# GNN gather: part of the row gathering moved from the Pool queue to SP, with the x2, x and row-table transfers moved from SP to ACT

A Trainium2 kernel in raw Bass, reviewed for correctness before it was run.

## The reference

~~~python
import numpy as np
import jax
import jax.numpy as jnp
def _softmax(x, axis=-1):
    return jax.nn.softmax(x, axis=axis)
def _gelu(x):
    return jax.nn.gelu(x, approximate=True)
def _silu(x):
    return jax.nn.silu(x)
def _sigmoid(x):
    return jax.nn.sigmoid(x)
def _layernorm(x, axis=-1, eps=1e-05):
    m = jnp.mean(x, axis=axis, keepdims=True)
    v = jnp.var(x, axis=axis, keepdims=True)
    return (x - m) / jnp.sqrt(v + eps)
def _scatter_add(tgt, idx, src, axis=0):
    return tgt.at[idx].add(src)
def _segment_sum(src, seg, n):
    return jax.ops.segment_sum(src, seg, n)
kernel_name = 'mk_gnn_ffn_d1_gnn_r8_90a7f8'
def setup_inputs(seed: int=0):
    np.random.seed(seed)
    _w = jnp.asarray
    def _rec_inputs():
        import jax
        import jax.numpy as jnp
        _gk = jax.random.key(seed)
        x = -0.0002117 + 1 * jax.random.normal(jax.random.fold_in(_gk, 1), (12500, 256), jnp.float32)
        _s = jax.random.randint(jax.random.fold_in(_gk, 2), (100000,), 0, 12500, jnp.int32)
        _d = jax.random.randint(jax.random.fold_in(_gk, 3), (100000,), 0, 12500, jnp.int32)
        _loop = jnp.arange(12500, dtype=jnp.int32)
        src = jnp.concatenate([_s, _d, _loop])
        dst = jnp.concatenate([_d, _s, _loop])
        _o = jnp.argsort(dst, stable=True)
        src = src[_o]
        dst = dst[_o]
        edge_weight = jax.random.uniform(jax.random.fold_in(_gk, 12), (212500,), jnp.float32, 0.0, 1)
        return (x, src, dst, edge_weight)
    x, src, dst, edge_weight = _rec_inputs()
    def _L0_gnn_setup():
        import jax, jax.numpy as jnp
        import numpy as np
        N_NODES = 12500
        N_EDGES = 400000
        IN_FEATS = 256
        OUT_FEATS = 256
        key = jax.random.key(seed)
        k1, k2, k3, k4, k5, k6 = jax.random.split(key, 6)
        features = jax.random.normal(k1, (N_NODES, IN_FEATS), dtype=jnp.float32)
        edge_src = jax.random.randint(k2, (N_EDGES,), 0, N_NODES, dtype=jnp.int64)
        edge_dst = jnp.sort(jax.random.randint(k3, (N_EDGES,), 0, N_NODES, dtype=jnp.int64))
        edge_weight = jax.random.uniform(k4, (N_EDGES,), dtype=jnp.float32)
        bound = 1.0 / np.sqrt(IN_FEATS)
        W = jax.random.uniform(k5, (OUT_FEATS, IN_FEATS), dtype=jnp.float32, minval=-bound, maxval=bound)
        b = jax.random.uniform(k6, (OUT_FEATS,), dtype=jnp.float32, minval=-bound, maxval=bound)
        return {'features': features, 'edge_src': edge_src, 'edge_dst': edge_dst, 'edge_weight': edge_weight, 'W': W, 'b': b}
    _L0_gnn_all = _L0_gnn_setup()
    _L0_gnn_in = {k: v for k, v in _L0_gnn_all.items() if k in ('W', 'b')}
    del _L0_gnn_all
    def _L0_ffn_setup():
        import jax, jax.numpy as jnp
        import numpy as np
        C = 256
        HID = 1024
        E = 8
        TEMP = 1.0
        key = jax.random.key(seed)
        ks = jax.random.split(key, 7)
        x = jax.random.normal(ks[0], (8, 2048, C), dtype=jnp.float32)
        W1 = jax.random.normal(ks[1], (C, HID), dtype=jnp.float32) * 0.02
        b1 = jnp.zeros((HID,), dtype=jnp.float32)
        Wg = jax.random.normal(ks[2], (HID, E), dtype=jnp.float32) * 0.02
        bg = jnp.zeros((E,), dtype=jnp.float32)
        Wd = jax.random.normal(ks[3], (E, HID, C), dtype=jnp.float32) * 0.02
        bd = jnp.zeros((E, C), dtype=jnp.float32)
        return {'x': x, 'W1': W1, 'b1': b1, 'Wg': Wg, 'bg': bg, 'Wd': Wd, 'bd': bd}
    _L0_ffn_all = _L0_ffn_setup()
    _L0_ffn_in = {k: v for k, v in _L0_ffn_all.items() if k in ('W1', 'b1', 'Wg', 'bg', 'Wd', 'bd')}
    del _L0_ffn_all
    return {'x': x, 'src': src, 'dst': dst, 'edge_weight': edge_weight, 'L0_gnn_W': _L0_gnn_in['W'], 'L0_gnn_b': _L0_gnn_in['b'], 'L0_ffn_W1': _L0_ffn_in['W1'], 'L0_ffn_b1': _L0_ffn_in['b1'], 'L0_ffn_Wg': _L0_ffn_in['Wg'], 'L0_ffn_bg': _L0_ffn_in['bg'], 'L0_ffn_Wd': _L0_ffn_in['Wd'], 'L0_ffn_bd': _L0_ffn_in['bd']}
def reference(x, src, dst, edge_weight, L0_gnn_W, L0_gnn_b, L0_ffn_W1, L0_ffn_b1, L0_ffn_Wg, L0_ffn_bg, L0_ffn_Wd, L0_ffn_bd):
    import jax
    import jax.numpy as jnp
    def _L0_gnn_ref(features, edge_src, edge_dst, edge_weight, W, b):
        import jax, jax.numpy as jnp
        import numpy as np
        N_NODES = 12500
        N_EDGES = 400000
        IN_FEATS = 256
        OUT_FEATS = 256
        msgs = features[edge_src] * edge_weight[:, None]
        agg = jax.ops.segment_sum(msgs, edge_dst, num_segments=N_NODES, indices_are_sorted=True)
        return jnp.einsum('ni,oi->no', agg, W) + b
    def _L0_ffn_ref(x, W1, b1, Wg, bg, Wd, bd):
        import jax, jax.numpy as jnp
        import numpy as np
        C = 256
        HID = 1024
        E = 8
        TEMP = 1.0
        orig_shape = x.shape
        xf = x.reshape(-1, orig_shape[-1])
        H = jax.nn.gelu(xf @ W1 + b1, approximate=False)
        probs = jax.nn.softmax((H @ Wg + bg) / TEMP, axis=-1)
        assign = jnp.argmax(probs, axis=-1)
        out = jnp.zeros_like(xf)
        for e in range(Wd.shape[0]):
            y = H @ Wd[e] + bd[e]
            sel = (assign == e)[:, None]
            out = out + jnp.where(sel, probs[:, e:e + 1] * y, 0.0)
        return out.reshape(orig_shape)
    x = x + _L0_gnn_ref(_layernorm(x, axis=-1), src, dst, edge_weight, L0_gnn_W, L0_gnn_b)
    x = x + _L0_ffn_ref(_layernorm(x, axis=-1)[None], L0_ffn_W1, L0_ffn_b1, L0_ffn_Wg, L0_ffn_bg, L0_ffn_Wd, L0_ffn_bd)[0]
    return x
_drawn_inputs = setup_inputs
def setup_inputs(seed=0):
    import zlib
    import numpy as np
    out = dict(_drawn_inputs(seed))
    spreads = {'L0_ffn_b1': (0.0, 0.8), 'L0_ffn_bg': (0.0, 0.667), 'L0_ffn_bd': (0.0, 0.8)}
    factors = {'L0_ffn_W1': 4.502, 'L0_ffn_Wg': 4.807, 'L0_ffn_Wd': 5.504}
    for name, (base, spread) in spreads.items():
        noise = np.random.default_rng([zlib.crc32(name.encode()), seed]).standard_normal(out[name].shape)
        drawn = base * np.exp(spread * noise) if base else spread * noise
        out[name] = jnp.asarray(drawn.astype(out[name].dtype))
    for name, factor in factors.items():
        out[name] = (out[name] * factor).astype(out[name].dtype)
    return out
~~~

## The kernel before

This version passed the check below.

Parts that the change does not touch are left out, as marked.

~~~python
from contextlib import ExitStack
import concourse.bass as bass
from concourse import mybir
F32 = mybir.dt.float32
I32 = mybir.dt.int32
ALU = mybir.AluOpType
ACT = mybir.ActivationFunctionType
AX = mybir.AxisListType
DVE = mybir.EngineType.DVE
PE = mybir.EngineType.PE
P = 128
N = 12500
C = 256
KC = C // P
HID = 1024
HC = HID // P
E = 8
EPS = 1e-5
GROUP = 512
QB = GROUP // P
NF = -(-N // GROUP)
NODES = NF * GROUP
NB = NODES // P
EDGES = 212500
STEP_TILES = 16
NG = -(-EDGES // (P * STEP_TILES))
SECTIONS = 3
OCT = 8
OCTS = STEP_TILES // OCT
SPAN = 80
LANES = 32
COVER = 2
HALF_LANES = LANES // 2
TILES = NG * STEP_TILES
TABLE = TILES + STEP_TILES
STEPS = NG + NF
SLOT = GROUP + P
NS = 1 << (2 + -(-STEP_TILES * P // GROUP) - 1).bit_length()
ACC0 = STEP_TILES
MM0 = SECTIONS * STEP_TILES
GATE_COLS = LANES
ROW = C + HID + E
LOGITS = C + HID
LN_ROWS = 10
LN_CHUNKS = NB // LN_ROWS
NT = (N + E * (P - 1)) // P
RING2 = 4
ROUNDS = NT // RING2
REACH = GROUP // P + 1
LIST_COLS = E * REACH
LIST_WIDTH = -(-N // P) + REACH + 1
IOTA = max(P, STEPS, NB, NT)
PAD_ROW = N + (-N) % 64
RSQRT_MAGIC = float(0x5F3759DF)
RSQRT_LINKS = 13
FFN_LINKS = 8 + RSQRT_LINKS
LIST_LINKS = 15
class Ticker:
    def __init__(self, eng, sem, base, between=None):
        self.eng, self.sem, self.base, self.n, self.between = eng, sem, base, 0, between
    def __call__(self, ins):
        self.n += 1
        ins.then_inc(self.sem, 1)
        if self.between:
            self.between()
        self.eng.wait_ge(self.sem, self.base + self.n)
def build(nc, x, srcT, dstT, wT, gnn_WT, gnn_b, W1, b1T, Wg, bg, Wd, bd, out):
    assert PAD_ROW + P <= NODES and NB % LN_ROWS == 0
    ctx = ExitStack()
    with ctx:
        def sb(name, shape, dt=F32):
            return ctx.enter_context(nc.sbuf_tensor(name, shape, dt))
        def psum(name, shape=(P, 512), dt=F32):
            return ctx.enter_context(nc.psum_tensor(name, list(shape), dt))
        def sem(name):
            return ctx.enter_context(nc.semaphore(name))
        xn_dram = nc.dram_tensor("xn_table", (NODES, C), F32, kind="Internal").ap()
        row_dram = nc.dram_tensor("row_table", (NODES, ROW), F32, kind="Internal").ap()
        big = sb("big", [P, NB * C])
        ln_rows = big[:, :].rearrange("p (r c) -> p r c", c=C)
        xring = big[:, 0:SECTIONS * STEP_TILES * C].rearrange("p (t c) -> p t c", c=C)
        agg0 = SECTIONS * STEP_TILES * C
        agg = big[:, agg0:agg0 + KC * NS * SLOT].rearrange("p (k n) -> p k n", k=KC)
        wd = big[:, 0:E * HC * C].rearrange("p (a c) -> p a c", c=C)
        after_wd = E * HC * C
        bd_bc = big[:, after_wd:after_wd + E * C]
        after_wd = max(after_wd + E * C, agg0 + KC * NS * SLOT)
        slot_at = after_wd + 2 * QB * C + GROUP
        assert slot_at + QB * P <= NB * C
        xg, xn2 = (big[:, after_wd + a * QB * C:after_wd + (a + 1) * QB * C].rearrange("p (q c) -> p q c", c=C)
                   for a in range(2))
        gate_parts = big[:, after_wd + 2 * QB * C:slot_at]
        slot_oh = big[:, slot_at:slot_at + QB * P].rearrange("p (q n) -> p q n", n=P)
        src_i = sb("src_i", [P, TABLE], I32)
        w_f = sb("w_f", [P, TABLE])
        rel_f = sb("rel_f", [P, TABLE])
        shift_f = sb("shift_f", [P, TILES // OCT])
        off_i = sb("off_i", [1, TILES], I32)
        octs_i = sb("octs_i", [1, NG, 2 + OCTS], I32)
        steps_i = sb("steps_i", [P, STEPS, 6], I32)
        stage = sb("stage", [P, SECTIONS, STEP_TILES], I32)
        parts = sb("parts", [P, OCTS, C])
        sel = parts[:, :, :].rearrange("p a b -> p (a b)").rearrange("p (s n) -> p s n", n=P)
        place = sb("place", [P, OCTS, SPAN])
        iota2 = sb("iota2", [P, 2, LANES])
        selv = sb("sel_narrow", [P, SECTIONS * STEP_TILES * LANES])
        wt = sb("wt", [P, KC, C])
        w1 = sb("w1", [P, KC, HID])
# ... lines 109 to 116 left out
        upper = sb("upper", [P, P])
        iota_i = sb("iota_i", [P, IOTA], I32)
        iota = sb("iota", [P, IOTA])
        part_i = sb("part_i", [P, 1], I32)
        part = sb("part", [P, 1])
        hidT = sb("hidT", [P, HC, GROUP])
        rows = sb("rows", [P, QB, ROW])
        aggs = sb("aggs", [P, KC, GROUP])
        xn2T = sb("xn2T", [P, KC, GROUP])
        stats = sb("stats", [P, 2 * LN_ROWS, 6])
        meanvar = sb("meanvar", [P, NB, 2])
# ... lines 128 to 132 left out
        count = sb("count", [P, E])
        full_i = sb("full_i", [P, E], I32)
        column0 = sb("column0", [P, E])
        e_rank = sb("e_rank", [P, E])
# ... lines 137 to 142 left out
        col_oh = sb("col_oh", [P, QB, LIST_COLS])
        perm_i = rel_f[:, 0:NT].bitcast(I32)
        texp_i = rel_f[:, NT:3 * NT].bitcast(I32).rearrange("p (t a) -> p t a", a=2)
        scr = hidT[:, :, :].rearrange("p a b -> p (a b)")
        scr2 = rows[:, :, :].rearrange("p a b -> p (a b)")
        dst_i = scr[:, 0:TABLE].bitcast(I32)
        base_i = scr[:, TABLE:2 * TABLE].bitcast(I32)
        base_f = scr2[:, 0:TILES]
        rem_i = scr2[0:1, TILES:2 * TILES].bitcast(I32)
        slot_i = scr2[0:1, 2 * TILES:3 * TILES].bitcast(I32)
        slot_f = scr2[:, 2 * TILES:3 * TILES]
        sel_narrow = selv[:, :].rearrange("p (s n) -> p s n", n=LANES)
        step_masks = selv[:, 0:2 * STEPS + 2 * NG]
        span_tile, span_oct = (xn2T[:, a, 0:NG] for a in range(2))
        u = [selv[:, a * STEPS:(a + 1) * STEPS] for a in range(7)]
        small = xn2T[:, :, :].rearrange("p a b -> p (a b)")
        e_mod, e_pad, e_cum, e_start = (small[:, a * E:(a + 1) * E] for a in range(4))
        first_i = small[:, 4 * E:5 * E].bitcast(I32)
        part1 = small[:, P:P + 1]
        tile0, owner, empty, node = (small[:, 2 * P + a * P:2 * P + a * P + NT] for a in range(4))
        merged = gate_parts[:, 0:NT + LIST_WIDTH]
        list_rank = slice(2 * GATE_COLS, 2 * GATE_COLS + QB * E)
# ... lines 165 to 173 left out
        s_ln_stat = sem("ln_stat")
        s_ln_coef = sem("ln_coef")
        s_ln_applied = sem("ln_applied")
        s_xn_stored = sem("xn_stored")
        s_edges = sem("edges_loaded")
        s_src = sem("sources_loaded")
        s_weights = sem("weights_loaded")
        s_pool_c = sem("pool_consts")
        s_tab = sem("tables_dve")
        s_masks = sem("step_masks_ready")
        s_tabs = sem("tables_ready")
        s_onehot = sem("expert_onehot_ready")
        s_pos = sem("positions_ready")
        s_cnt_mm = sem("count_matmul")
        s_staged = sem("staged")
        s_pass = sem("pool_waits_passed")
        s_pass_dve = sem("dve_waits_passed")
        s_gath = [sem(f"gathered{h}") for h in range(SECTIONS)]
        s_sel = sem("sel_ready")
        s_edge_mm = sem("edge_matmul_done")
        s_narrow_eq = sem("narrow_onehots")
        s_narrow = sem("narrow_sels_ready")
        s_parts = sem("parts_ready")
        s_placed = sem("parts_placed")
        s_acc = sem("accumulated")
        s_aggs = sem("aggs_ready")
        s_ffn = sem("ffn_dve")
        s_z = sem("z_done")
        s_xg = sem("xg_loaded")
        s_x2_st = sem("x2_stored")
        s_lg = sem("logits_ready")
        s_xn2 = sem("xn2_ready")
        s_xt = sem("xn2T_transposed")
        s_xtc = sem("xn2T_copied")
        s_h = sem("hidden_matmul_done")
        s_gelu = sem("gelu_done")
        s_tr = sem("hidden_transposed")
# ... lines 211 to 213 left out
        s_g = sem("gate_done")
        s_rows = sem("rows_ready")
        s_rows_free = sem("rows_free")
        s_rows_st = sem("rows_stored")
        s_wd = sem("wd_loaded")
        s_bd = sem("bd_loaded")
# ... lines 220 to 226 left out
        s_r2free = sem("routed_row_free")
        s_st2 = sem("routed_staged")
        s_g2 = [sem(f"routed_gathered{i}") for i in range(RING2)]
        s_t2 = sem("routed_transposed")
        s_c2 = sem("routed_copied")
        s_y2 = sem("routed_product")
        s_o2 = sem("routed_out_ready")
        s_n2 = sem("routed_negmax")
        s_e2 = sem("routed_expsum")
        s_d2 = sem("routed_prob")
        s_tl = sem("routed_product_read")
        s_st = [sem(f"routed_stored{i}") for i in range(RING2)]
        grow = [rows[:, i, :] for i in range(RING2)]
        hT2 = [hidT[:, i * 2:i * 2 + 2, :].rearrange("p a b -> p (a b)").rearrange("p (c s) -> p c s", c=HC)
               for i in range(RING2)]
        ybuf = [xg[:, i, :] for i in range(RING2)]
        tbuf = [xn2[:, i, :] for i in range(RING2)]
        st_in = stage[:, 0, 0:RING2]
        st_out = sb("st_out", [P, RING2], I32)
        negmax = sb("negmax", [P, RING2])
        expv = sb("expv", [P, RING2, E])
        esum = sb("esum", [P, RING2])
        prob = sb("prob", [P, RING2])
        psT2 = [psA, psH, psE, [psG, psR]]
        psY2 = [psT2[i][0][:, 0:C] for i in range(RING2)]
        def load_values(ap, engine, top):
            return nc.values_load_multi_w_load_instructions(ap, engines=(engine,), min_val=0, max_val=top)[1]
        def step_field(load, k, a, b, engine, top):
            return load(steps_i[0:1, bass.ds(k, 1), a:b].rearrange("a b c -> a (b c)"), engine, top)
        def load_columns(ap, engine, top):
            return nc.values_load_multi_w_load_instructions(
                ap, engines=(engine,), min_val=0, max_val=top,
                skip_runtime_bounds_check_because="columns and kinds are worked out within their bounds")[1]
        block = ctx.enter_context(nc.Block())
        @block.sync
        def _(sp):
            xr = x.rearrange("(p r) c -> p r c", p=P)
            for c in range(LN_CHUNKS):
                sp.dma_start(ln_rows[:, c * LN_ROWS:(c + 1) * LN_ROWS, :],
                             xr[:, c * LN_ROWS:(c + 1) * LN_ROWS, :]).then_inc(s_ln_load[c], 16)
            sp.dma_start(src_i[:, :], srcT[:, :]).then_inc(s_src, 16)
            sp.dma_start(dst_i, dstT[:, :]).then_inc(s_edges, 16)
            sp.dma_start(base_i, dstT[0, :].partition_broadcast(P)).then_inc(s_edges, 16)
            xnr = xn_dram.rearrange("(p r) c -> p r c", p=P)
            for c in range(LN_CHUNKS):
                sp.wait_ge(s_ln_applied, (c + 1) * LN_ROWS)
                sp.dma_start(xnr[:, c * LN_ROWS:(c + 1) * LN_ROWS, :],
                             ln_rows[:, c * LN_ROWS:(c + 1) * LN_ROWS, :]).then_inc(s_xn_stored, 16)
            sp.dma_start(w_f[:, :], wT[:, :]).then_inc(s_weights, 16)
            sp.dma_start(wt[:, :, :], gnn_WT.rearrange("(k p) o -> p k o", p=P)).then_inc(s_weights, 16)
            sp.dma_start(w1[:, :, :], W1.rearrange("(k p) h -> p k h", p=P)).then_inc(s_weights, 16)
            sp.dma_start(wg[:, :, :], Wg.rearrange("(c p) e -> p c e", p=P)).then_inc(s_weights, 16)
            sp.dma_start(b1[:, :], b1T[:, :]).then_inc(s_weights, 16)
            sp.dma_start(gnn_b_bc[:, :], gnn_b.partition_broadcast(P)).then_inc(s_weights, 16)
            sp.dma_start(bg_bc[:, :], bg.partition_broadcast(P)).then_inc(s_weights, 16)
            sp.sem_inc(s_rows_free, 1)
            sp.wait_ge(s_xn_stored, 16 * LN_CHUNKS)
            sp.dma_start(xg[:, :, :], x[0:GROUP, :].rearrange("(q p) c -> p q c", p=P)).then_inc(s_xg, 16)
            def store_x2(f):
                sp.wait_ge(s_xn2, f + 1)
                sp.dma_start(row_dram[bass.ds(f * GROUP, GROUP), 0:C].rearrange("(q p) c -> p q c", p=P),
                             xg[:, :, :]).then_inc(s_x2_st, 16)
                sp.wait_ge(s_x2_st, f * 16 + 16)
            def load_x(f):
                sp.dma_start(xg[:, :, :], x[bass.ds(f * GROUP, GROUP), :]
                             .rearrange("(q p) c -> p q c", p=P)).then_inc(s_xg, 16)
            def store_rows(f):
                sp.wait_ge(s_rows, f + 1)
                sp.dma_start(row_dram[bass.ds(f * GROUP, GROUP), C:ROW].rearrange("(q p) c -> p q c", p=P),
                             rows[:, :, C:ROW]).then_inc(s_rows_st, 16)
                sp.wait_ge(s_rows_st, f * 16 + 16)
                sp.sem_inc(s_rows_free, 1)
            store_x2(0)
            load_x(1)
            with sp.Fori(0, NF - 2) as f:
                store_x2(f + 1)
                load_x(f + 2)
                store_rows(f)
            store_x2(NF - 1)
            store_rows(NF - 2)
            sp.wait_ge(s_edge_mm, TILES + MM0)
            sp.wait_ge(s_ffn, (NF - 1) * FFN_LINKS + 2)
            for e in range(E):
                sp.dma_start(wd[:, e * HC:(e + 1) * HC, :],
                             Wd[e].rearrange("(c p) o -> p c o", p=P)).then_inc(s_wd, 16)
            sp.dma_start(bd_bc, bd.rearrange("e c -> (e c)").partition_broadcast(P)).then_inc(s_bd, 16)
            store_rows(NF - 1)
        @block.gpsimd
        def _(pool):
            nc.gpsimd.memset(ones[:, :], 1.0).then_inc(s_pool_c, 1)
            nc.gpsimd.iota(iota_i[:, :], [[1, IOTA]], base=0, channel_multiplier=0).then_inc(s_pool_c, 1)
            nc.gpsimd.iota(part_i[:, :], [[0, 1]], base=0, channel_multiplier=1).then_inc(s_pool_c, 1)
            pool.wait_ge(s_pool_c, 3)
            nc.gpsimd.affine_select(out=ident[:, :], in_=ones[:, :], compare_op=ALU.is_equal, fill=0.0,
                                    base=0, pattern=[[-1, P]], channel_multiplier=1).then_inc(s_pool_c, 1)
            nc.gpsimd.affine_select(out=upper[:, :], in_=ones[:, :], compare_op=ALU.is_gt, fill=0.0,
                                    base=0, pattern=[[1, P]], channel_multiplier=-1).then_inc(s_pool_c, 1)
            pool.wait_ge(s_src, 16)
            pool.wait_ge(s_xn_stored, 16 * LN_CHUNKS)
            def gather_section(g):
                h = g % SECTIONS
                for j in range(STEP_TILES):
                    if j % (STEP_TILES // 2) == 0:
                        pool.wait_ge(s_edge_mm, g * STEP_TILES + STEP_TILES // 2 + j)
                    nc.gpsimd.indirect_dma_start(
                        out=xring[:, h * STEP_TILES + j, :], out_offset=None, in_=xn_dram[:, :],
                        in_offset=bass.IndirectOffsetOnAxis(
                            ap=src_i[:, g * STEP_TILES + j:g * STEP_TILES + j + 1], axis=0)
                    ).then_inc(s_gath[h], 16)
            for g in range(NG):
                gather_section(g)
            def gather_routed(t, i):
                pool.wait_ge(s_r2free, t + 1)
                pool.sem_inc(s_pass, 1)
                nc.gpsimd.tensor_copy(st_in[:, i:i + 1], perm_i[:, bass.ds(t, 1)]).then_inc(s_st2, 1)
                pool.wait_ge(s_st2, t + 1)
                pool.sem_inc(s_pass, 1)
                nc.gpsimd.indirect_dma_start(
                    out=grow[i], out_offset=None, in_=row_dram[:, :],
                    in_offset=bass.IndirectOffsetOnAxis(ap=st_in[:, i:i + 1], axis=0)).then_inc(s_g2[i], 16)
            def scatter_routed(t, i):
                pool.wait_ge(s_o2, t + 1)
                pool.sem_inc(s_pass, 1)
                nc.gpsimd.indirect_dma_start(
                    out=out[:, :], out_offset=bass.IndirectOffsetOnAxis(ap=st_out[:, i:i + 1], axis=0),
                    in_=ybuf[i], in_offset=None, bounds_check=N - 1, oob_is_err=False).then_inc(s_st[i], 16)
            pool.wait_ge(s_perm, 1)
            pool.wait_ge(s_rows_free, NF + 1)
            for i in range(RING2):
                gather_routed(i, i)
            with pool.Fori(0, ROUNDS - 1) as r:
                for i in range(RING2):
                    gather_routed(r * RING2 + RING2 + i, i)
# ... lines 360 to 367 left out
        def _(act):
            for c in range(LN_CHUNKS):
                act.wait_ge(s_ln_coef, c + 1)
                with act.Fori(0, 2) as r2:
                    for j in range(LN_ROWS // 2):
                        r = bass.ds(r2 * (LN_ROWS // 2) + c * LN_ROWS + j, 1)
                        nc.scalar.activation(ln_rows[:, r, :], ln_rows[:, r, :], ACT.Identity, bias=nmr[:, r],
                                             scale=rstd[:, r]).then_inc(s_ln_applied, 1)
            act.wait_ge(s_weights, 16 * 7)
            def copy_xn2T(f):
                for k in range(KC):
                    act.wait_ge(s_xt, f * KC + k + 1)
                    nc.scalar.activation(xn2T[:, k, :], psH[k][:, :], ACT.Identity).then_inc(s_xtc, 1)
            def hidden(f):
                for c in range(HC):
                    act.wait_ge(s_h, f * HC + c + 1)
                    nc.scalar.activation(hidT[:, c, :], psH[c % 2][:, :], ACT.Gelu,
                                         bias=b1[:, c:c + 1]).then_inc(s_gelu, 1)
                act.wait_ge(s_gp, f + 1)
                nc.scalar.activation(gate_parts[:, :], psG[:, :], ACT.Identity).then_inc(s_gc, 1)
            copy_xn2T(0)
            with act.Fori(0, NF - 1) as f:
                hidden(f)
                copy_xn2T(f + 1)
            hidden(NF - 1)
            def routed_act(t, i):
                for k in range(2):
                    act.wait_ge(s_t2, t * 2 + k + 1)
                    nc.scalar.activation(hT2[i][:, k * 4:k * 4 + 4, :],
                                         psT2[i][k][:, :].rearrange("p (c s) -> p c s", c=4),
                                         ACT.Identity).then_inc(s_c2, 1)
                act.wait_ge(s_n2, t + 1)
                nc.scalar.activation(expv[:, i, :], grow[i][:, LOGITS:ROW], ACT.Exp,
                                     bias=negmax[:, i:i + 1], accum_out=esum[:, i:i + 1]).then_inc(s_e2, 1)
            with act.Fori(0, ROUNDS) as r:
                for i in range(RING2):
                    routed_act(r * RING2 + i, i)
            for t in range(ROUNDS * RING2, NT):
                routed_act(t, t % RING2)
        @block.tensor
        def _(pe):
            pe.sem_inc(s_edge_mm, MM0)
            pe.wait_ge(s_pool_c, 5)
            pe.wait_ge(s_masks, 1)
            nc.tensor.matmul(psG[:, 0:2 * STEPS + 2 * NG], ones[:, :], step_masks,
                             start=True, stop=True).then_inc(s_cnt_mm, 1)
            pe.wait_ge(s_weights, 16 * 7)
            pe.wait_ge(s_tabs, 1)
            def gather_step(g, h):
                pe.wait_ge(s_gath[h], (g + (SECTIONS - h)) * STEP_TILES * 16 // SECTIONS)
                wide, = load_columns(octs_i[0:1, bass.ds(g, 1), 0:1].rearrange("a b c -> a (b c)"), PE, 1)
                with pe.If(wide == 0):
                    pe.wait_ge(s_narrow, g + 1)
                    for o in range(OCTS):
                        for odd in range(2):
                            for j in range(OCT // 2):
                                t = h * STEP_TILES + o * OCT + 2 * j + odd
                                mm = nc.tensor.matmul(psQ[j * LANES:(j + 1) * LANES, o * C:(o + 1) * C],
                                                      sel_narrow[:, t, :], xring[:, t, :],
                                                      start=(odd == 0), stop=(odd == 1))
                    mm.then_inc(s_edge_mm, STEP_TILES)
                    for _ in range(COVER):
                        nc.tensor.matmul(psW[:, :], ident[:, :], w1[:, 0, 0:512], start=True, stop=True)
                    pe.wait_ge(s_parts, g + 1)
                    for o in range(OCTS):
                        for k in range(KC):
                            at = (o * KC + k) * SPAN
                            mm = nc.tensor.matmul(psW[:, at:at + SPAN], parts[:, o, k * P:(k + 1) * P],
                                                  place[:, o, :], start=True, stop=True)
                    mm.then_inc(s_placed, 1)
                with pe.If(wide == 1):
                    for j in range(STEP_TILES):
                        n = g * STEP_TILES + j
                        pe.wait_ge(s_sel, n + 1)
                        pe.wait_ge(s_acc, n + ACC0 - 1)
                        for k in range(KC):
                            mm = nc.tensor.matmul(psE[j % 2][:, k * P:(k + 1) * P],
                                                  xring[:, h * STEP_TILES + j, k * P:(k + 1) * P],
                                                  sel[:, j % 2, :], start=True, stop=True)
                        mm.then_inc(s_edge_mm, 1)
                    pe.sem_inc(s_placed, 1)
            def rank_list(b):
                pe.wait_ge(s_chosen, b + 1)
# ... lines 451 to 474 left out
            def transpose_xn2(f):
                pe.wait_ge(s_xn2, f + 1)
                for k in range(KC):
                    for q in range(QB):
                        mm = nc.tensor.transpose(psH[k][:, q * P:(q + 1) * P],
                                                 xn2[:, q, k * P:(k + 1) * P], ident[:, :])
                    mm.then_inc(s_xt, 1)
            def hidden(f, following=None):
                rank_list(f)
                pe.wait_ge(s_xtc, f * KC + KC)
# ... lines 485 to 500 left out
                if following is not None:
                    pe.wait_ge(s_xn2, f + 2)
                else:
                    pe.wait_ge(s_ev, f * (2 * QB))
# ... lines 505 to 517 left out
                mm.then_inc(s_g, 1)
            with pe.Fori(0, STEPS) as k:
                kind, n = step_field(load_values, k, 0, 2, PE, NG)
                for h in range(SECTIONS):
                    with pe.If(kind == h):
                        gather_step(n.with_bounds(min_val=0, max_val=NG - 1), h)
                with pe.If(kind == SECTIONS):
                    before = n.with_bounds(min_val=0, max_val=NF - 2)
                    hidden(before, before + 1)
                    transpose_xn2(before + 1)
                with pe.If(kind == SECTIONS + 1):
                    messages(0)
                    transpose_xn2(0)
            hidden(NF - 1)
            rank_list(NF)
            extend_list(NF)
            def transposes(t3, i):
                pe.wait_ge(s_g2[i], t3 * 16 + 16)
# ... lines 536 to 541 left out
            def product(t, i):
                e8 = pe.value_load(texp_i[0:1, bass.ds(t, 1), 0:1].rearrange("a b c -> a (b c)"),
                                   min_val=0, max_val=(E - 1) * HC)
                pe.wait_ge(s_c2, t * 2 + 2)
# ... lines 546 to 561 left out
        def _(dve):
# ... lines 563 to 740 left out
            def gather_step(g):
# ... lines 742 to 744 left out
                with dve.If(wide == 0):
# ... lines 746 to 751 left out
                    nc.vector.tensor_tensor(
                        place[:, :, :], iota[:, 0:SPAN].unsqueeze(1).to_broadcast([P, OCTS, SPAN]),
                        shift_f[:, bass.ds(g * OCTS, OCTS)].unsqueeze(2).to_broadcast([P, OCTS, SPAN]),
                        ALU.is_equal)
                    dve.wait_ge(s_edge_mm, g * STEP_TILES + STEP_TILES + MM0)
                    nc.vector.tensor_copy(parts[:, :, :], psQ[:, :].rearrange("p (o c) -> p o c", c=C)).then_inc(s_parts, 1)
                    narrow_onehots(g + 1, start)
# ... lines 759 to 763 left out
                with dve.If(wide == 1):
                    with dve.Fori(0, STEP_TILES // 2) as r:
                        for i in range(2):
                            n = g * STEP_TILES + r * 2 + i
                            nc.vector.tensor_scalar(sel[:, i, :], iota[:, 0:P], rel_f[:, bass.ds(n, 1)],
                                                    w_f[:, bass.ds(n, 1)], ALU.is_equal, ALU.mult).then_inc(s_sel, 1)
                            off, = load_columns(off_i[0:1, bass.ds(n, 1)], DVE, (NS - 1) * SLOT + GROUP - 1)
                            dve.wait_ge(s_edge_mm, n + 1 + MM0)
                            dve.wait_ge(s_acc, n + ACC0)
                            dve.sem_inc(s_pass_dve, 1)
# ... lines 774 to 846 left out
            def normalize(link, f):
                dve.wait_ge(s_z, f + 1)
                dve.wait_ge(s_xg, f * 16 + 16)
                x2 = xg[:, :, :]
                for a in range(2):
# ... lines 852 to 861 left out
                for q in range(QB):
                    o = nc.vector.tensor_scalar(xn2[:, q, :], x2[:, q, :], meanvar[:, q, 0:1],
                                                rstd[:, q:q + 1], ALU.subtract, ALU.mult)
                o.then_inc(s_xn2, 1)
            def second_part(tie, f):
                dve.wait_ge(s_rows_free, f + 1)
                dve.sem_inc(s_pass_dve, 1)
                for i in range(2 * QB):
                    half, q = i // QB, i % QB
                    dve.wait_ge(s_tr, f * (2 * QB) + i + 1)
                    nc.vector.tensor_copy(rows[:, q, C + half * 512:C + (half + 1) * 512],
                                          psA[i % 2][:, :]).then_inc(s_ev, 1)
                dve.wait_ge(s_g, f + 1)
                lg = rows[:, :, LOGITS:ROW]
                nc.vector.tensor_tensor(lg, psE[0][:, 0:QB * E].rearrange("p (q e) -> p q e", e=E),
                                        bg_bc[:, :].unsqueeze(1).to_broadcast([P, QB, E]), ALU.add
                                        ).then_inc(s_lg, 1)
                dve.wait_ge(s_lg, f + 1)
                dve.wait_ge(s_ev, f * (2 * QB) + 2 * QB)
                dve.sem_inc(s_rows, 1)
                choose(tie, f)
            with dve.Fori(0, STEPS) as k:
                kind, n = step_field(load_values, k, 0, 2, DVE, NG)
                with dve.If(kind >= SECTIONS):
                    g, f = step_field(load_values, k, 2, 4, DVE, NG)
                    slot, spill = step_field(load_columns, k, 4, 6, DVE, NS * SLOT)
                    f = f.with_bounds(min_val=0, max_val=NF - 1)
                    slot = slot.with_bounds(min_val=0, max_val=(NS - 1) * SLOT)
                    spill = spill.with_bounds(min_val=0, max_val=(NS - 1) * SLOT + GROUP)
                    link = Ticker(dve, s_ffn, f * FFN_LINKS)
                    take_sums(link, f, g, slot, spill)
                    normalize(link, f)
                    assert link.n == FFN_LINKS, link.n
                with dve.If(kind == SECTIONS):
                    before = n.with_bounds(min_val=0, max_val=NF - 2)
                    tie = Ticker(dve, s_rt, before * LIST_LINKS)
                    rank_choices(tie, before)
                    add_to_lists(tie, before)
                    second_part(tie, before)
                    assert tie.n == LIST_LINKS, tie.n
                with dve.If(kind < SECTIONS):
                    gather_step(n.with_bounds(min_val=0, max_val=NG - 1))
            tie = Ticker(dve, s_rt, (NF - 1) * LIST_LINKS)
            rank_choices(tie, NF - 1)
            add_to_lists(tie, NF - 1)
            second_part(tie, NF - 1)
            rank_choices(tie, NF)
            add_to_lists(tie, NF)
            route = Ticker(dve, s_rt, (NF - 1) * LIST_LINKS + tie.n)
            nc.vector.tensor_scalar(part1, part[:, :], float(PAD_ROW + 1), None, ALU.add)
            e_int = e_mod.bitcast(I32)
            route(nc.vector.tensor_scalar(e_int, count[:, :], float(P - 1), None, ALU.add))
            route(nc.vector.tensor_scalar(e_int, e_int, ~(P - 1) & 0xFFFF, None, ALU.bitwise_and))
# ... lines 915 to 917 left out
            route(nc.vector.tensor_scalar(first_i, e_start, 1.0 / P, None, ALU.mult))
            firsts = load_columns(first_i[0:1, :], DVE, NT)
            for e in range(E):
                route(nc.vector.tensor_copy(merged[:, bass.ds(firsts[e], LIST_WIDTH)], lists[:, e, :]))
            route(nc.vector.tensor_scalar(tile0, iota[:, 0:NT], float(P), None, ALU.mult))
            route(nc.vector.tensor_scalar(owner, tile0, e_start[:, 1:2], None, ALU.is_ge))
# ... lines 924 to 930 left out
            route(nc.vector.tensor_scalar(empty, empty, 1.0, None, ALU.add))
            route(nc.vector.scalar_tensor_tensor(out=node, in0=empty, scalar=part1, in1=node_of,
                                                 op0=ALU.mult, op1=ALU.add))
            nc.vector.tensor_scalar(perm_i[:, :], node, -1.0, None, ALU.add).then_inc(s_perm, 1)
            dve.wait_ge(s_perm, 1)
            dve.wait_ge(s_bd, 16)
            dve.sem_inc(s_r2free, RING2)
            def row_max(t3, i):
                dve.wait_ge(s_g2[i], t3 * 16 + 16)
                nc.vector.tensor_reduce(negmax[:, i:i + 1], grow[i][:, LOGITS:ROW], AX.X, ALU.max,
                                        negate=True).then_inc(s_n2, 1)
            def routed_tile(t, t3, i, first, last):
# ... lines 943 to 945 left out
                nc.vector.reciprocal(prob[:, i:i + 1], esum[:, i:i + 1]).then_inc(s_d2, 1)
                e256 = dve.value_load(texp_i[0:1, bass.ds(t, 1), 1:2].rearrange("a b c -> a (b c)"),
                                      min_val=0, max_val=(E - 1) * C)
                if not first:
                    dve.wait_ge(s_st[i], t3 * 16)
                nc.vector.tensor_copy(st_out[:, i:i + 1], perm_i[:, bass.ds(t, 1)])
                dve.wait_ge(s_y2, t + 1)
                nc.vector.tensor_tensor(tbuf[i], psY2[i], bd_bc[:, bass.ds(e256, C)], ALU.add).then_inc(s_tl, 1)
                dve.wait_ge(s_tl, t + 1)
                dve.wait_ge(s_d2, t + 1)
# ... lines 956 to 958 left out
                dve.wait_ge(s_o2, t + 1)
                dve.sem_inc(s_r2free, 1)
            row_max(0, 0)
            for i in range(RING2):
                routed_tile(i, 0, i, True, False)
            with dve.Fori(1, ROUNDS - 1) as r:
                for i in range(RING2):
                    routed_tile(r * RING2 + i, r, i, False, False)
            for t in range((ROUNDS - 1) * RING2, NT):
                routed_tile(t, t // RING2, t % RING2, False, t == NT - 1)
def kernel(**inputs):
    import numpy as np
    import concourse.bacc as bacc
    from concourse.bass_utils import run_bass_kernel_spmd as run
    def edges(name, fill):
        a = np.ascontiguousarray(inputs[name])
        full = np.full((TABLE * P,), fill, a.dtype)
        full[:EDGES] = a
        return np.ascontiguousarray(full.reshape(TABLE, P).T)
    gate = np.zeros((HID, GATE_COLS), np.float32)
    gate[:, :E] = inputs["L0_ffn_Wg"]
    x = np.zeros((NODES, C), np.float32)
    x[:N] = inputs["x"]
    arrays = {
        "x": x,
        "srcT": edges("src", 0),
        "dstT": edges("dst", N - 1),
        "wT": edges("edge_weight", 0),
        "gnn_WT": np.ascontiguousarray(np.asarray(inputs["L0_gnn_W"]).T),
        "gnn_b": np.ascontiguousarray(inputs["L0_gnn_b"]),
        "W1": np.ascontiguousarray(inputs["L0_ffn_W1"]),
        "b1T": np.ascontiguousarray(np.asarray(inputs["L0_ffn_b1"]).reshape(HC, P).T),
        "Wg": gate,
        "bg": np.ascontiguousarray(inputs["L0_ffn_bg"]),
        "Wd": np.ascontiguousarray(inputs["L0_ffn_Wd"]),
        "bd": np.ascontiguousarray(inputs["L0_ffn_bd"]),
    }
    nc = bacc.Bacc("TRN2", target_bir_lowering=False, num_devices=1)
    feeds, args = {}, []
    for name, a in arrays.items():
        feeds[f"in_{name}"] = a
        args.append(nc.dram_tensor(f"in_{name}", a.shape, mybir.dt.from_np(a.dtype), kind="ExternalInput").ap())
    args.append(nc.dram_tensor("out_0", (N, C), F32, kind="ExternalOutput").ap())
    build(nc, *args)
    r = run(nc, [feeds], core_ids=[0])
    return r.results[0]["out_0"]
~~~

## The change

Every ninth section, the last of its sixteen edge tiles is no longer fetched by a Pool indirect gather. SP reads that tile's 128 source indices into registers, copies the rows one by one from `xn_dram` into a DRAM staging tile, and loads the tile into its ring slot once the slot is free. To leave SP free for this, storing x2, loading the next x group and storing the hidden rows move into ACT's instruction stream between its activations. The aim is to relieve the Pool queue, which paces the edge phase, without changing any value computed.

~~~diff
--- before.py
+++ after.py
@@ -7,8 +7,9 @@
 ACT = mybir.ActivationFunctionType
 AX = mybir.AxisListType
 DVE = mybir.EngineType.DVE
 PE = mybir.EngineType.PE
+SP = mybir.EngineType.SP
 P = 128
 N = 12500
 C = 256
 KC = C // P
@@ -32,13 +33,18 @@
 COVER = 2
 HALF_LANES = LANES // 2
 TILES = NG * STEP_TILES
 TABLE = TILES + STEP_TILES
+CYCLE = 9
+ROW_SECTION = 6
+ROW_TILES = -(-(NG - ROW_SECTION) // CYCLE)
+ROWS_AT_ONCE = 8
 STEPS = NG + NF
 SLOT = GROUP + P
 NS = 1 << (2 + -(-STEP_TILES * P // GROUP) - 1).bit_length()
 ACC0 = STEP_TILES
 MM0 = SECTIONS * STEP_TILES
+ROW_SLOT_FREE = (ROW_SECTION + 1) * STEP_TILES
 GATE_COLS = LANES
 ROW = C + HID + E
 LOGITS = C + HID
 LN_ROWS = 10
@@ -63,9 +69,9 @@
         ins.then_inc(self.sem, 1)
         if self.between:
             self.between()
         self.eng.wait_ge(self.sem, self.base + self.n)
-def build(nc, x, srcT, dstT, wT, gnn_WT, gnn_b, W1, b1T, Wg, bg, Wd, bd, out):
+def build(nc, x, srcT, srcR, dstT, wT, gnn_WT, gnn_b, W1, b1T, Wg, bg, Wd, bd, out):
     assert PAD_ROW + P <= NODES and NB % LN_ROWS == 0
     ctx = ExitStack()
     with ctx:
         def sb(name, shape, dt=F32):
@@ -74,8 +80,9 @@
             return ctx.enter_context(nc.psum_tensor(name, list(shape), dt))
         def sem(name):
             return ctx.enter_context(nc.semaphore(name))
         xn_dram = nc.dram_tensor("xn_table", (NODES, C), F32, kind="Internal").ap()
+        tile_dram = nc.dram_tensor("row_tiles", (ROW_TILES * P, C), F32, kind="Internal").ap()
         row_dram = nc.dram_tensor("row_table", (NODES, ROW), F32, kind="Internal").ap()
         big = sb("big", [P, NB * C])
         ln_rows = big[:, :].rearrange("p (r c) -> p r c", c=C)
         xring = big[:, 0:SECTIONS * STEP_TILES * C].rearrange("p (t c) -> p t c", c=C)
@@ -188,8 +195,12 @@
         s_staged = sem("staged")
         s_pass = sem("pool_waits_passed")
         s_pass_dve = sem("dve_waits_passed")
         s_gath = [sem(f"gathered{h}") for h in range(SECTIONS)]
+        s_row_src = sem("row_sources_loaded")
+        s_pass_sp = sem("sp_waits_passed")
+        s_row = [sem(f"rows_landed{a}") for a in range(ROWS_AT_ONCE)]
+        s_row_tile = sem("row_tile_ready")
         s_sel = sem("sel_ready")
         s_edge_mm = sem("edge_matmul_done")
         s_narrow_eq = sem("narrow_onehots")
         s_narrow = sem("narrow_sels_ready")
@@ -241,8 +252,9 @@
                for i in range(RING2)]
         ybuf = [xg[:, i, :] for i in range(RING2)]
         tbuf = [xn2[:, i, :] for i in range(RING2)]
         st_in = stage[:, 0, 0:RING2]
+        row_src = sb("row_src", [1, P], I32)
         st_out = sb("st_out", [P, RING2], I32)
         negmax = sb("negmax", [P, RING2])
         expv = sb("expv", [P, RING2, E])
         esum = sb("esum", [P, RING2])
@@ -278,40 +290,33 @@
             sp.dma_start(wg[:, :, :], Wg.rearrange("(c p) e -> p c e", p=P)).then_inc(s_weights, 16)
             sp.dma_start(b1[:, :], b1T[:, :]).then_inc(s_weights, 16)
             sp.dma_start(gnn_b_bc[:, :], gnn_b.partition_broadcast(P)).then_inc(s_weights, 16)
             sp.dma_start(bg_bc[:, :], bg.partition_broadcast(P)).then_inc(s_weights, 16)
-            sp.sem_inc(s_rows_free, 1)
             sp.wait_ge(s_xn_stored, 16 * LN_CHUNKS)
             sp.dma_start(xg[:, :, :], x[0:GROUP, :].rearrange("(q p) c -> p q c", p=P)).then_inc(s_xg, 16)
-            def store_x2(f):
-                sp.wait_ge(s_xn2, f + 1)
-                sp.dma_start(row_dram[bass.ds(f * GROUP, GROUP), 0:C].rearrange("(q p) c -> p q c", p=P),
-                             xg[:, :, :]).then_inc(s_x2_st, 16)
-                sp.wait_ge(s_x2_st, f * 16 + 16)
-            def load_x(f):
-                sp.dma_start(xg[:, :, :], x[bass.ds(f * GROUP, GROUP), :]
-                             .rearrange("(q p) c -> p q c", p=P)).then_inc(s_xg, 16)
-            def store_rows(f):
-                sp.wait_ge(s_rows, f + 1)
-                sp.dma_start(row_dram[bass.ds(f * GROUP, GROUP), C:ROW].rearrange("(q p) c -> p q c", p=P),
-                             rows[:, :, C:ROW]).then_inc(s_rows_st, 16)
-                sp.wait_ge(s_rows_st, f * 16 + 16)
-                sp.sem_inc(s_rows_free, 1)
-            store_x2(0)
-            load_x(1)
-            with sp.Fori(0, NF - 2) as f:
-                store_x2(f + 1)
-                load_x(f + 2)
-                store_rows(f)
-            store_x2(NF - 1)
-            store_rows(NF - 2)
+            sp.sem_inc(s_row_tile, 1)
+            with sp.Fori(0, ROW_TILES) as t:
+                sp.dma_start(row_src[0:1, :], srcR[bass.ds(t * (CYCLE * STEP_TILES) + ROW_SECTION * STEP_TILES + STEP_TILES - 1, 1), :]
+                             ).then_inc(s_row_src, 16)
+                sp.wait_ge(s_row_src, t * 16 + 16)
+                sp.sem_inc(s_pass_sp, 1)
+                with sp.Fori(0, P // ROWS_AT_ONCE) as p8:
+                    node = load_columns(row_src[0:1, bass.ds(p8 * ROWS_AT_ONCE, ROWS_AT_ONCE)], SP, N - 1)
+                    for a in range(ROWS_AT_ONCE):
+                        sp.dma_start(tile_dram[bass.ds(t * P + p8 * ROWS_AT_ONCE + a, 1), :],
+                                     xn_dram[bass.ds(node[a], 1), :]).then_inc(s_row[a], 16)
+                for a in range(ROWS_AT_ONCE):
+                    sp.wait_ge(s_row[a], t * (16 * P // ROWS_AT_ONCE) + 16 * P // ROWS_AT_ONCE)
+                sp.sem_inc(s_pass_sp, 1)
+                sp.wait_ge(s_edge_mm, t * (CYCLE * STEP_TILES) + ROW_SLOT_FREE)
+                sp.sem_inc(s_pass_sp, 1)
+                sp.dma_start(xring[:, STEP_TILES - 1, :], tile_dram[bass.ds(t * P, P), :]).then_inc(s_row_tile, 16)
             sp.wait_ge(s_edge_mm, TILES + MM0)
             sp.wait_ge(s_ffn, (NF - 1) * FFN_LINKS + 2)
             for e in range(E):
                 sp.dma_start(wd[:, e * HC:(e + 1) * HC, :],
                              Wd[e].rearrange("(c p) o -> p c o", p=P)).then_inc(s_wd, 16)
             sp.dma_start(bd_bc, bd.rearrange("e c -> (e c)").partition_broadcast(P)).then_inc(s_bd, 16)
-            store_rows(NF - 1)
         @block.gpsimd
         def _(pool):
             nc.gpsimd.memset(ones[:, :], 1.0).then_inc(s_pool_c, 1)
             nc.gpsimd.iota(iota_i[:, :], [[1, IOTA]], base=0, channel_multiplier=0).then_inc(s_pool_c, 1)
@@ -324,9 +329,9 @@
             pool.wait_ge(s_src, 16)
             pool.wait_ge(s_xn_stored, 16 * LN_CHUNKS)
             def gather_section(g):
                 h = g % SECTIONS
-                for j in range(STEP_TILES):
+                for j in range(STEP_TILES - (g % CYCLE == ROW_SECTION)):
                     if j % (STEP_TILES // 2) == 0:
                         pool.wait_ge(s_edge_mm, g * STEP_TILES + STEP_TILES // 2 + j)
                     nc.gpsimd.indirect_dma_start(
                         out=xring[:, h * STEP_TILES + j, :], out_offset=None, in_=xn_dram[:, :],
@@ -384,13 +389,49 @@
                     nc.scalar.activation(hidT[:, c, :], psH[c % 2][:, :], ACT.Gelu,
                                          bias=b1[:, c:c + 1]).then_inc(s_gelu, 1)
                 act.wait_ge(s_gp, f + 1)
                 nc.scalar.activation(gate_parts[:, :], psG[:, :], ACT.Identity).then_inc(s_gc, 1)
+            def store_x2(f):
+                act.wait_ge(s_xn2, f + 1)
+                act.dma_start(row_dram[bass.ds(f * GROUP, GROUP), 0:C].rearrange("(q p) c -> p q c", p=P),
+                              xg[:, :, :]).then_inc(s_x2_st, 16)
+            def load_x(f):
+                act.wait_ge(s_x2_st, f * 16)
+                act.dma_start(xg[:, :, :], x[bass.ds(f * GROUP, GROUP), :]
+                              .rearrange("(q p) c -> p q c", p=P)).then_inc(s_xg, 16)
+            def store_rows(f):
+                act.wait_ge(s_rows, f + 1)
+                act.dma_start(row_dram[bass.ds(f * GROUP, GROUP), C:ROW].rearrange("(q p) c -> p q c", p=P),
+                              rows[:, :, C:ROW]).then_inc(s_rows_st, 16)
+            def free_rows(stored):
+                act.wait_ge(s_rows_st, stored * 16)
+                act.sem_inc(s_rows_free, 1)
+            act.sem_inc(s_rows_free, 1)
+            store_x2(0)
             copy_xn2T(0)
-            with act.Fori(0, NF - 1) as f:
+            load_x(1)
+            hidden(0)
+            store_x2(1)
+            copy_xn2T(1)
+            load_x(2)
+            store_rows(0)
+            with act.Fori(1, NF - 2) as f:
                 hidden(f)
+                free_rows(f)
+                store_x2(f + 1)
                 copy_xn2T(f + 1)
+                load_x(f + 2)
+                store_rows(f)
+            hidden(NF - 2)
+            free_rows(NF - 2)
+            store_x2(NF - 1)
+            copy_xn2T(NF - 1)
+            store_rows(NF - 2)
             hidden(NF - 1)
+            free_rows(NF - 1)
+            store_rows(NF - 1)
+            free_rows(NF)
+            act.wait_ge(s_x2_st, NF * 16)
             def routed_act(t, i):
                 for k in range(2):
                     act.wait_ge(s_t2, t * 2 + k + 1)
                     nc.scalar.activation(hT2[i][:, k * 4:k * 4 + 4, :],
@@ -413,9 +454,14 @@
                              start=True, stop=True).then_inc(s_cnt_mm, 1)
             pe.wait_ge(s_weights, 16 * 7)
             pe.wait_ge(s_tabs, 1)
             def gather_step(g, h):
-                pe.wait_ge(s_gath[h], (g + (SECTIONS - h)) * STEP_TILES * 16 // SECTIONS)
+                if h == 0:
+                    nth = (g + SECTIONS) // SECTIONS
+                    pe.wait_ge(s_gath[h], (nth * (CYCLE // SECTIONS * STEP_TILES - 1) + 2) // (CYCLE // SECTIONS) * 16)
+                    pe.wait_ge(s_row_tile, nth // (CYCLE // SECTIONS) * 16 + 1)
+                else:
+                    pe.wait_ge(s_gath[h], (g + (SECTIONS - h)) * STEP_TILES * 16 // SECTIONS)
                 wide, = load_columns(octs_i[0:1, bass.ds(g, 1), 0:1].rearrange("a b c -> a (b c)"), PE, 1)
                 with pe.If(wide == 0):
                     pe.wait_ge(s_narrow, g + 1)
                     for o in range(OCTS):
@@ -981,8 +1027,9 @@
     x[:N] = inputs["x"]
     arrays = {
         "x": x,
         "srcT": edges("src", 0),
+        "srcR": np.ascontiguousarray(edges("src", 0).T),
         "dstT": edges("dst", N - 1),
         "wT": edges("edge_weight", 0),
         "gnn_WT": np.ascontiguousarray(np.asarray(inputs["L0_gnn_W"]).T),
         "gnn_b": np.ascontiguousarray(inputs["L0_gnn_b"]),
~~~

## The check

The check is the build for the chip, then a run in the instruction-level simulator with its race detector on. The run must end, and the outputs must be finite and agree with the reference within bounds. The ways it can end:

A. it passes
B. a data race: two accesses to the same memory (SBUF, PSUM or DRAM) that nothing orders, a PSUM bank conflict among them
C. a semaphore race: a wait that different increments can meet, or an increment or clear that is not ordered with a wait and can change what the wait sees
D. deadlock or hang: instructions wait on each other for ever, whether the build finds the cycle, the simulator stops, or the run times out
E. NaN or inf turns up in an output or on the way
F. wrong values: finite, but they differ from the reference by more than the check allows
G. a read of memory that was never written or still holds another tile's data, or an access out of bounds
H. the build refuses the kernel: no space, an operand or instruction that the hardware rules do not allow, or a check of the builder such as low-precision accumulation
I. the chip stops the program with an error

## The review, before the run

**Sizes.** NG = 104, NF = 25, TILES = 1664. ROW_TILES = ceil(98/9) = 11, so row tiles belong to sections 6, 15, …, 96, all with h = 0. The `srcR` row is 144t + 111 = (6+9t)·16 + 15, at most 1551 of 1680. `tile_dram` rows reach 1407 of 1408. `srcR` is `edges(...).T`, shape [TABLE, P], and its place in `arrays` matches `build`.

**`s_gath[0]`.** Pool issues 15 gathers when `g % CYCLE == ROW_SECTION`. PE waits for (47·nth+2)//3 gathers. For nth = 1..6 that is 16, 32, 47, 63, 79, 94, which equals the running totals. This relies on `//` rounding down, because some of these quotients are inexact while the old one was exact.

**`s_row_tile`.** It starts at 1 and gains 16 per tile. PE waits for 1, 1, 17, 17, 17, 33, …, 177, and the final total is 177. Tile t+1 is issued only after section 12+9t, and PE reaches that section only after waiting for tile t. No two increments compete. The Trainium skill's DMA page advises a DMA semaphore that starts at 0 and is waited on at multiples of 16. This one is offset by 1, but the waits are still unambiguous.

**Ring slot 15.** SP waits for 112 + 144t. After section 3+9t, `s_edge_mm` is 48 + 16(4+9t) = 112 + 144t, so the old reader is done, in wide steps as well. Pool's next write there, at section 9+9t, waits until section 6+9t is done. No cycle exists: section 3+9t needs only tiles 0..t-1.

**`s_row[a]`.** Each gets 16 DMAs of 16 per trip and is waited on at 256(t+1), the full total. `tile_dram` is read only after all eight waits. `row_src` is refilled after SP's register loads in program order, and those values have already addressed completed DMAs.

**ACT counts.** Stores of x2 cover 0, 1, 2..23, 24. Loads of x cover 1, 2, 3..24. Row stores cover 0, 1..22, 23, 24. `s_rows_free` totals 1+22+1+1+1 = 26 = NF+1, which Pool waits for. `second_part(f)` needs f+1 and gets it from `free_rows(f)`.

**Deadlock.** `free_rows(f)` now follows ACT's `hidden(f)`, which waits on `s_gp`. DVE's evacuation of the transposes waits on `s_rows_free`. This is safe if PE finishes the gate partials before the transposes that need `s_ev`. Those lines are not shown, but the `s_xn2`/`s_ev` guard followed by `s_g` fits that order. `load_x(f+1)` is issued before `hidden(f)`, so `normalize(f+1)` is not starved.

**`wd` loads.** They used to follow the `s_xn2` wait of group 24. Now only `s_edge_mm` and `s_ffn >= (NF-1)*FFN_LINKS + 2` guard the `agg` region. That is sound if `take_sums` is done with `agg` by its second link, which looks like what the +2 means.

**Least trusted place: the tail of ACT.** `free_rows(NF)` comes before `act.wait_ge(s_x2_st, NF * 16)`. Pool's first four routed gathers read `row_dram` columns 0:C after `s_rows_free`, and no wait on `s_x2_st` covers `store_x2(NF - 1)` for them. In time, that store finishes a whole FFN group earlier. `store_rows(NF-1)` follows it on the same ACT queue over the same 128 partitions. By the Trainium skill's DMA page, a semaphore write lands after earlier writes from its SDMA engine.

Whether the detector objects can be judged from the passing version. There, consecutive `scatter_routed` DMAs into `out[:, :]` are unordered except by queue and actual rows. So the detector either orders one queue, tracks real rows, or does not compare indirect DRAM sides. With real rows, the first tiles hold early nodes of expert 0, and only padding (rows 12544 and up) could touch group 24. Later gathers are ordered through ACT and DVE. The reuse of `xg` as `ybuf` is covered, because ACT's wait precedes `routed_act`. Moving the wait above `free_rows(NF)` would be cleaner.

**Space and numerics.** `row_src` adds 512 bytes per partition to an already full SBUF; a rough sum still fits. The same rows reach the same matmuls, so numerics are unchanged.

A 0.62, B 0.19, C 0.03, D 0.06, E 0.01, F 0.02, G 0.01, H 0.05, I 0.01
Forecast: A

## The result

The version passed the check. It also gave the right result on a Trainium2 chip.

## Which parts matter

Each of these was run through the same check:

- the change without its part at lines 245 to 306 (from `st_out = sb("st_out", [P, RING2], I32)`) of the kernel before: deadlocked ("DeadlockException: Deadlock detected! / simulate(): machine quiescent with 6 timeline(s) still parked — deadlock: /   core 0 I-10437: parked on SemWait { wait: SyncWait { sync_type: semaphore, id: 140, ant_name: Some("row_tile_ready"), wait_mode: sem_ge_reg, wait_value: None, wait_reg: Some("PE_tmp_6663") }, receive_overhead_ns: 12 }")

## Why

The run ended with right outputs and no race reported in the simulator, and the outputs were right on a chip too. The code accounts for most of it.

**Gather counts.** Pool skips one gather where `g % CYCLE == ROW_SECTION`; all such sections have h = 0. PE waits for `(nth * 47 + 2) // 3 * 16` with the constants put in. For nth = 1 to 6 that is 16, 32, 47, 63, 79, 94 gathers, exactly what Pool has issued. The division must round down: rounding 49/3 up would ask for 17 before section 0, while Pool's next write into that ring part waits on PE (not run).

**The sixteenth tile.** PE also waits `pe.wait_ge(s_row_tile, nth // (CYCLE // SECTIONS) * 16 + 1)`: 1, 1, 17, and so on. SP adds 1 once and 16 per tile. Only one tile load is in flight, since tile t+1 needs section 12+9t done, which comes after PE's wait for tile t. Keeping the starting 1 but dropping the `+ 1` from the wait would let PE pass after 15 of 16 engine increments (not run).

The run with a part left out tests this handshake. With the old SP code, nothing increments `s_row_tile`. In code order the holder, `sp.sem_inc(s_row_tile, 1)` and the loop's `.then_inc(s_row_tile, 16)`, belongs in the SP block. The waiter stands later, at the top of PE's `gather_step`, ahead of its matmuls. PE then waits for increments that never come, as "parked on SemWait" for "row_tile_ready" says. That run shows that the wait is live and SP must feed it; it does not test the numbers.

**Slot reuse.** SP waits for 144t + 112. After section 3+9t, the slot's last reader, `s_edge_mm` is 48 + 16(4+9t), the same value. Pool's next write to the slot, in section 9+9t, waits for 160 + 144t, the count after section 6+9t. A `ROW_SLOT_FREE` smaller by `STEP_TILES` would let SP overwrite a tile still to be multiplied (not run).

**Staging.** Each `s_row[a]` gets 16 row copies of 16 per tile and is waited on only at 256(t+1), the full total. `tile_dram` has separate rows for every tile, so it is never reused.

**ACT order.** `free_rows(f)` stands before `store_rows(f)`. DVE's `second_part(f)` needs `s_rows_free` at f+1 and posts `s_rows` after that wait. With the two swapped, ACT would wait for DVE and DVE for ACT (not run). The total is 1+22+1+1+1 = 26, which Pool's `NF + 1` asks for. `load_x(f+1)` is issued before `hidden(f)`, so the wait of `normalize(f+1)` on `s_xg` does not depend on that `hidden`. PE's side of this order is partly in omitted lines; the finished run settles it.

**The tail.** `free_rows(NF)` precedes `act.wait_ge(s_x2_st, NF * 16)`, so Pool's first four routed gathers have no wait on `store_x2(NF - 1)` itself. They do wait, through `s_rows_free`, for the full count of `store_rows(NF - 1)`, issued later on the same ACT queue. Both stores have 128 partitions outermost. By the Trainium skill's DMA page, each then uses all 16 engines, and an engine's semaphore write lands after its earlier writes. Later gathers wait for `s_r2free`, which depends on ACT work placed after its `s_x2_st` wait.

Not settled: whether the detector accepted the tail through queue order or for another reason; what `s_pass_sp`, on which nothing printed waits, contributes; and whether the change is faster. That the second `s_ffn` link ends the use of `agg` rests on omitted lines.

## On a chip

This version also gave the right result on a Trainium2 chip, but one right result leaves run-to-run timing open. The weakest order found there is `store_x2(NF - 1)` before the first routed gathers: by the skill's DMA page it rests on the strongly ordered semaphore writes of a later store over the same 16 engines, not on a wait for that store. No repeated chip runs are shown.

## The review in hindsight

The forecast was right. What decided it was replacing each formula by numbers: "For nth = 1..6 that is 16, 32, 47, 63, 79, 94, which equals the running totals", the match of 112 + 144t on both sides of the ring slot, and the count of 26 for `s_rows_free`. The deadlock without the SP part agrees with its picture of `s_row_tile` as the handshake between SP and PE.

It also found a place with no direct wait, the tail of ACT, and gave the right kind of argument for it: same queue, same 128 partitions, ordered semaphore writes.

One supporting step is weaker. "With real rows, the first tiles hold early nodes of expert 0, and only padding (rows 12544 and up) could touch group 24" assumes that expert 0 owns enough nodes outside group 24 to fill the first four tiles. With fewer than 512, nodes of group 24 could also fall there. Nothing printed states that count, so this branch was not closed. Likewise "In time, that store finishes a whole FFN group earlier" speaks of timing, not of order. Neither changed the forecast. The SBUF space rested on a rough sum that is not shown.

## What to carry to other kernels

When part of a producer's work moves to another engine, list every increment that the consumer now needs and check each wait against the running totals over a full cycle. The run without the new producer shows that a missing feed parks the consumer for good. When DMA issue moves onto an engine that also computes, check that each release stands before the wait that depends on it. Where a store is covered only by a later store's semaphore, prefer a wait on the store's own semaphore, which the skill's DMA page names as the ordering an author has. Failing that, check at least that every engine of the earlier store also carries the later one, because that order holds per engine.
